# Two-layer audio tower with attention, expert gating, recurrent mixing and routing

A Trainium2 kernel in raw Bass, and a series of changes to it. Each change is traced through the code, then its result is given.

The 64 sequences are split into `C` = 4 chunks of `PP` = 8 pairs, and the two sequences of a pair lie in the two 64-partition halves with `T` = 45 tokens each. `schedule` builds one list, `ORDER`, of (step, index, chunk) entries, and the tensor, vector, scalar and gpsimd queues each walk that list and issue their share of every step. Each chunk owns a stretch of the SBUF tensor `arena`, addressed by slots that are reused over time, and two PSUM banks, `bank(c, 0)` and `bank(c, 1)`. The sync queue loads constants and routed weights and stores the output. Named semaphores order the engines: a step waits for the value in `COUNT`, the ordinal of an entry among the entries of its name.

## The inputs

The reference program's inputs, by name, type and shape:

~~~text
x: float32 [64, 375, 16]
L0_tok_W: float32 [64, 256]
L0_tok_b: float32 [64]
L0_tok_gamma: float32 [64]
L0_tok_beta: float32 [64]
L0_attn_Wq: float32 [64, 64]
L0_attn_Wk: float32 [32, 64]
L0_attn_Wv: float32 [32, 64]
L0_attn_Wo: float32 [64, 64]
L0_ffn_gate_w: float32 [64, 8]
L0_ffn_gate_b: float32 [8]
L0_ffn_W1: float32 [8, 64, 128]
L0_ffn_b1: float32 [8, 128]
L0_ffn_W2: float32 [8, 128, 64]
L0_ffn_b2: float32 [8, 64]
L1_attn_x_mix: float32 [6, 64]
L1_attn_W_r: float32 [64, 64]
L1_attn_W_k: float32 [64, 64]
L1_attn_W_v: float32 [64, 64]
L1_attn_W_o: float32 [64, 64]
L1_attn_A_w: float32 [64, 64]
L1_attn_B_w: float32 [64, 64]
L1_attn_b_w: float32 [64]
L1_attn_A_a: float32 [64, 64]
L1_attn_B_a: float32 [64, 64]
L1_attn_b_a: float32 [64]
L1_attn_A_g: float32 [64, 128]
L1_attn_B_g: float32 [128, 64]
L1_attn_k_k: float32 [64]
L1_attn_k_a: float32 [64]
L1_attn_r_k: float32 [64]
L1_attn_gn_w: float32 [64]
L1_attn_gn_b: float32 [64]
L1_ffn_route_id: int32 [64]
L1_ffn_Wi: float32 [128, 64]
L1_ffn_bi: float32 [128]
L1_ffn_Wr: float32 [2, 16, 128, 128]
L1_ffn_br: float32 [2, 16, 128]
L1_ffn_Ws: float32 [2, 1, 128, 128]
L1_ffn_bs: float32 [2, 1, 128]
L1_ffn_Wo: float32 [64, 128]
L1_ffn_bo: float32 [64]
~~~

## The kernel

This version passes the check below. Parts that the changes do not touch are left out, as marked.

~~~python
import numpy as np
import concourse.bass as bass
from concourse import mybir
from contextlib import ExitStack
B, S_IN, F_IN = 64, 375, 16
PATCH, STRIDE, D = 16, 8, 64
T = (S_IN - PATCH) // STRIDE + 1
NH, NKV, HD = 8, 4, 8
E, HID = 8, 128
NR = 16
NL = 2
C = 4
PP = B // 2 // C
W = PP * T
LEVELS = (2, 4, 8, 16)
DECAY = -0.6065306597126334
SS_SCALE = 2.0 ** 20
NEG = -1.0e30
GROUPS = [
    [("tokA", 64), ("tokB", 64), ("mean", 128), ("vecs", 36)],
    [("wq", 128), ("wqr", 128), ("wk", 128), ("wkr", 128), ("wv", NKV * HD), ("cosq", T), ("sinq", T),
     ("cosk", T), ("sink", T), ("headmask", NH), ("identf", 128), ("identd", T), ("wo", 128)],
# ... lines 23 to 28 left out
COL, GROUP_OF, N_CONST = {}, {}, 0
GROUP_RANGE = []
# ... lines 31 to 37 left out
VECS = ["tok_b", "gamma", "beta", "b_w", "b_a", "k_k", "k_a", "r_k", "gn_w", "gn_b", "bi", "bo",
        "eps_ln", "eps_gn", "zero", "ten_ln2", "mix0", "mix1", "mix2", "mix3", "mix4", "mix5", "eidx", "shared",
        "cw_mid", "cw_low", "rb_mid", "rb_low", "feat0", "feat1", "tok0", "tok1", "tok", "early0", "early1"]
H_, N_ = 0, W
def slot(i):
    return i * W
QBD_, KX_, VD_ = 5 * W, 8 * W, 16 * W
PB_ = VD_ + PP * 2 * NKV * 18
PT_ = PB_ + 512
XT_ = PT_ + 512
CH = T // 1 + 1
M4_, L_, TT_, U_, Y_ = slot(11), slot(9), slot(3), slot(19), slot(3)
KR_, X_, VT_, LT_, TB_, SA_ = ((slot(1), slot(17)), (slot(5), slot(7)), (slot(1), slot(17)), (slot(10), slot(15)),
                               (slot(5), slot(7)), (slot(5), slot(19)))
WG1_ = slot(19) + PP * D
ARENA = WG1_ + 2 * PP * 128
CW_ = slot(13) + 160
SEMS = """rb_steps r_steps g_steps cst0 cst1 cst2 cst3 cst4 cst_bf ids psum0 init oneka rb_split
r_id r_oh wsI
tok_mm tok_y h0 ln_mean ln_xc ln_sq ln_var ln_log ln_rs ln_out
q_mm q_mul q_sum q_bd k_mm k_mul k_sum kx v_mm vd s_mm s_max s_sub s_exp pt_mm pt_ev pv_mm o_rec att
attT_mm attT wo_mm h1
gate_mm g_sub g_exp cw cwT_mm c_hi c_r c_mid cwT b2_mm b2_add
hid_mm gelu y_mm cwb y_mul acc
delta xi rk_mm rk vw_mm vw aw_mm aw_aa aw_sg ab_mm ab g_hid g_sig gg_mm gg cs ep em kk0 kk_sq kk_mm kk_cl kk_ln kk_rs
kk bt0 bt tk kp kt kr1 krr krb bon0 bon_mm bon vt_mm vt
m_mm m_ev lv1 tt1 ltb ttb lt32 sab x_mm x_ev t_mm t_ev u_mm u_ev y_mm2 y_ev z_mm z_ev w_mm sa o_mm o_ev
gn_a gn_b2 gn_g ro_mm h3 f_mm f_relu r_mm r_relu fo_mm fo out_done""".split()
LNS = ["lt", "l1", "l2", "l3", "gn", "l4"]
SEMS += [f"x{c}" for c in range(C)] + [f"wg{l}_{c}" for l in range(NL) for c in range(C)]
def schedule():
    order = []
    def stage(*steps):
        for name, i in steps:
            order.extend((name, i, c) for c in range(C))
    def norm(k):
        stage(("mean", k), ("var", k))
    stage(("tok", 0))
    norm(0)
    norm(1)
    stage(("q", 0), ("k", 0), ("v", 0), ("s", 0), ("e", 0))
    for i in range(PP):
        for c in range(C):
            order.append(("t", i, c))
            if i < PP - 1:
                order.append(("s", i + 1, c))
            order.append(("pv", i, c))
            if i < PP - 1:
                order.append(("e", i + 1, c))
    stage(("attT", 0), ("wo", 0))
    norm(2)
    stage(("gate", 0))
    order.append(("top2", 0, 0))
    stage(("cwT", 0), ("cw2", 0), ("b2", 0))
    for i in range(E):
        stage(("hid", i), ("y", i))
    norm(3)
    stage(("rk", 0), ("vw", 0), ("aw", 0), ("ab", 0), ("gh", 0), ("gg", 0), ("kk", 0), ("bon", 0), ("m", 0), ("m", 1),
          ("vt", 0))
    for i in range(len(LEVELS)):
        stage(("lx", i), ("lt", i))
# ... lines 99 to 104 left out
ORDER = schedule()
COUNT = {}
for _name, _i, _c in ORDER:
    COUNT[_name, _i, _c] = 1 + sum(1 for key in COUNT if key[0] == _name)
def audio_tower(nc, xT, consts, masks_bf, route, wr, out):
    fp32, bf16, i32 = mybir.dt.float32, mybir.dt.bfloat16, mybir.dt.int32
    ALU, ACT, AX = mybir.AluOpType, mybir.ActivationFunctionType, mybir.AxisListType
    ctx = ExitStack()
    with ctx:
        def sb(name, shape, dt):
            return ctx.enter_context(nc.sbuf_tensor(name, shape, dt))
        sem = {n: ctx.enter_context(nc.semaphore(n)) for n in SEMS}
        K = sb("K", [128, N_CONST], fp32)
        KB = sb("KB", [128, 128 + T + E * 128], bf16)
        arena = sb("arena", [128, C, ARENA], fp32)
        WG0 = sb("WG0", [128, B, 128], fp32)
        rid = sb("rid", [1, B], i32)
        ride = sb("ride", [1, B], i32)
        ridb = sb("ridb", [3 * (NR + 1), B], i32)
        oneh = sb("oneh", [3 * (NR + 1), B], bf16)
        rb_split = sb("rb_split", [3 * (NR + 1), 2, NL * 128], bf16)
        smax = sb("smax", [128, C, NH], fp32)
        orec = sb("orec", [128, C, NH], fp32)
        oneka = sb("oneka", [128, 1], fp32)
        PS = ctx.enter_context(nc.psum_tensor("PS", [128, 2 * C, 512], fp32))
        def k(name, lo=0, hi=None, p0=0, p1=128):
            o, w = COL[name]
            return K[p0:p1, o + lo:o + (w if hi is None else hi)]
        def vec(name):
            o = COL["vecs"][0] + VECS.index(name)
            return K[:, o:o + 1]
        def a(c, off, n=W, p0=0, p1=128):
            return arena[p0:p1, c, off:off + n]
        def pair(ap, t=T):
            return ap.rearrange("q (p t) -> q p t", t=t)
        def bank(c, b, n=W, lo=0, p0=0, p1=128):
            return PS[p0:p1, 2 * c + b, lo:lo + n]
        def both(c, n=W):
            return PS[:, 2 * c:2 * c + 2, 0:n]
        def over_pairs(ap, n=PP):
            return ap.unsqueeze(1).broadcast_to([ap.shape[0], n, ap.shape[1]])
        def half(c, off, j, lo, n, rows=T):
            return arena[64 * j:64 * j + rows, c, off + lo:off + lo + n]
        def halves(ap):
            return ap.rearrange("q (b w) -> q b w", b=2)
        def to_bank(c, b, n, j, i, rows):
            return PS[64 * j:64 * j + rows, 2 * c + b, n * i:n * i + n]
        def m2(c):
            return a(c, M4_, 4 * W).rearrange("q (p u t) -> q p u t", u=4, t=T)[:, :, 2, :]
        def gate(r, n=C * PP * E):
            return a(0, slot(14) + C * PP * E * r, n)
        def part_bf(c, i):
            return a(c, slot(i), W // 2).bitcast(bf16)
        rtmp = a(0, ARENA - 4 * B, 4 * B, 0, 1).rearrange("q (r b) -> q r b", b=B)
        identb, maskb, selb = KB[:, 0:128], KB[:, 128:128 + T], KB[:, 128 + T:]
        LN_EXP = "natural_log_exp_and_others"
        NORM_SLOTS = {p: (slot(2), slot(3)) for p in LNS}
# ... lines 162 to 164 left out
        def _(sp):
            def load_consts(g):
                lo, hi = GROUP_RANGE[g]
                sp.dma_start(K[:, lo:hi], consts[:, lo:hi]).then_inc(sem[f"cst{g}"], 16)
# ... lines 169 to 174 left out
            sp.dma_start(rid[:], route[0:1, :]).then_inc(sem["ids"], 16)
            sp.dma_start(ridb[:], route[0:1, :].broadcast_to([3 * (NR + 1), B])).then_inc(sem["ids"], 16)
            for g in (2, 3, 4):
                load_consts(g)
# ... lines 179 to 188 left out
                            dst = WG0[:, 2 * PP * c + n, :] if l == 0 else a(c, WG1_ + 128 * n, 128)
                            sp.dma_start(dst, wr[:, bass.ds(e * 128 + l * (NR + 1) * 128, 128)]).then_inc(
                                sem[f"wg{l}_{c}"], 16)
            for c in range(C):
                sp.wait_ge(sem["fo"], c + 1)
                sp.dma_start(out[:, c * W:(c + 1) * W], a(c, slot(6))).then_inc(sem["out_done"], 16)
            sp.wait_ge(sem["out_done"], 16 * C)
        @block.gpsimd
        def _(pool):
            g = nc.gpsimd
            for c in range(C):
                g.memset(a(c, QBD_, 3 * W), 0.0)
                g.memset(a(c, PB_, 512), 1.0)
                g.memset(a(c, VD_, PP * 2 * NKV * 18), 0.0).then_inc(sem["init"], 1)
            pool.wait_ge(sem["cst4"], 16)
            pool.wait_ge(sem["cst1"], 16)
            for l in range(NL):
                ws = k("Ws", 128 * l, 128 * l + 128)
                g.tensor_tensor(ws, ws, k("identf"), ALU.add).then_inc(sem["wsI"], 1)
            for name, i, c in ORDER:
                n = COUNT[name, i, c]
                if name == "q":
                    pool.wait_ge(sem["q_mul"], n)
                    g.tensor_tensor(a(c, slot(2)), a(c, slot(2)), a(c, slot(3)), ALU.add).then_inc(sem["q_sum"], 1)
                elif name == "k":
                    pool.wait_ge(sem["k_mul"], n)
# ... lines 215 to 221 left out
                elif name == "y":
                    pool.wait_ge(sem["y_mul"], n)
                    if i:
                        pool.wait_ge(sem["acc"], COUNT["y", i - 1, c])
                    g.tensor_tensor(a(c, H_), a(c, H_), a(c, slot(3 + i % 2)), ALU.add).then_inc(sem["acc"], 1)
                elif name == "kk":
                    pool.wait_ge(sem["kk"], n)
                    g.tensor_tensor(a(c, slot(5)), a(c, slot(3)), a(c, slot(15)), ALU.mult).then_inc(sem["bt0"], 1)
                    pool.wait_ge(sem["bt0"], n)
                    g.tensor_tensor(a(c, slot(5)), a(c, slot(5)), a(c, slot(14)), ALU.mult).then_inc(sem["bt"], 1)
                    pool.wait_ge(sem["kp"], n)
                    g.tensor_tensor(a(c, slot(7)), a(c, slot(10)), a(c, slot(14)), ALU.mult).then_inc(sem["kt"], 1)
                    g.tensor_tensor(a(c, slot(12)), a(c, slot(9)), a(c, slot(13)), ALU.mult).then_inc(sem["krr"], 1)
                elif name == "m":
                    pool.wait_ge(sem["m_ev"], n)
# ... lines 237 to 251 left out
        def _(act):
            s = nc.scalar
            loaded = [None]
            def tables(name):
                if loaded[0] != name:
                    s.preload_act_table_set(name)
                    loaded[0] = name
            tables(LN_EXP)
            act.wait_ge(sem["cst0"], 16)
            for name, i, c in ORDER:
# ... lines 262 to 269 left out
                elif name == "var":
# ... lines 271 to 273 left out
                    s.activation(a(c, sq), bank(c, 1), ACT.Ln,
                                 bias=vec("eps_gn" if LNS[i] == "gn" else "eps_ln")).then_inc(sem["ln_log"], 1)
                    act.wait_ge(sem["ln_log"], n)
                    s.activation(a(c, sq), a(c, sq), ACT.Exp, scale=-0.5).then_inc(sem["ln_rs"], 1)
                elif name == "q":
                    if c == 0:
                        act.wait_ge(sem["init"], C)
                    act.wait_ge(sem["q_sum"], n)
                    for j in range(2):
# ... lines 283 to 286 left out
                elif name == "e":
                    pb = a(c, PB_, 512).rearrange("q (h t) -> q h t", t=64)[:, :, 0:T]
                    tables(LN_EXP)
                    act.wait_ge(sem["s_sub"], COUNT["s", i, c])
                    s.activation(pb, pb, ACT.Exp).then_inc(sem["s_exp"], 1)
                elif name == "t":
# ... lines 293 to 308 left out
                elif name == "hid":
                    tables("gelu_and_others")
                    act.wait_ge(sem["hid_mm"], n)
                    s.activation(halves(a(c, slot(6), 2 * W)), both(c), ACT.Gelu,
                                 bias=k("b1", i, i + 1)).then_inc(sem["gelu"], 1)
                elif name == "y":
                    act.wait_ge(sem["y_mm"], n)
# ... lines 316 to 351 left out
                elif name == "bon":
                    act.wait_ge(sem["krr"], n)
                    for j in range(2):
                        kr = a(c, KR_[j], 2 * W).rearrange("q (p u t) -> q p u t", u=2, t=T)
                        last = s.activation(kr[:, :, 1, :], pair(a(c, slot(12))), ACT.Copy, scale=vec(f"feat{j}"))
                    last.then_inc(sem["krb"], 1)
                elif name == "m":
                    act.wait_ge(sem["m_ev"], n)
# ... lines 360 to 363 left out
                elif name == "vt":
                    act.wait_ge(sem["vt_mm"], n)
                    for j in range(2):
                        last = s.activation(a(c, VT_[j], 512), bank(c, 0, 512), ACT.Copy, scale=vec(f"tok{j}"))
                    last.then_inc(sem["vt"], 1)
                elif name == "lt" and i == len(LEVELS) - 1:
                    act.wait_ge(sem["t_ev"], n)
# ... lines 371 to 396 left out
                elif name == "r":
                    act.wait_ge(sem["r_mm"], n)
                    s.activation(halves(a(c, slot(4 if i == 0 else 2), 2 * W)), both(c), ACT.Relu).then_inc(
                        sem["r_relu"], 1)
        @block.vector
        def _(dve):
# ... lines 403 to 408 left out
            def route_ids():
                rows = 3 * (NR + 1)
                dve.wait_ge(sem["ids"], 32)
                v.tensor_scalar(rtmp[:, 0, :], rid[:], 0.0, None, ALU.is_ge).then_inc(sem["r_steps"], 1)
                v.tensor_scalar(rtmp[:, 1, :], rid[:], float(NR - 1), None, ALU.is_le).then_inc(sem["r_steps"], 1)
                v.tensor_scalar(rtmp[:, 2, :], rid[:], float(-NR), None, ALU.add).then_inc(sem["r_steps"], 1)
                v.tensor_scalar(oneh[:], ridb[:], vec("eidx")[0:rows, :], vec("shared")[0:rows, :],
                                ALU.is_equal, ALU.max).then_inc(sem["r_oh"], 1)
                dve.wait_ge(sem["r_steps"], 2)
                v.tensor_tensor(rtmp[:, 3, :], rtmp[:, 0, :], rtmp[:, 1, :], ALU.mult).then_inc(sem["r_steps"], 1)
                dve.wait_ge(sem["r_steps"], 4)
                v.tensor_tensor(rtmp[:, 0, :], rtmp[:, 3, :], rtmp[:, 2, :], ALU.mult).then_inc(sem["r_steps"], 1)
                dve.wait_ge(sem["r_steps"], 5)
                v.tensor_scalar(ride[:], rtmp[:, 0, :], float(NR), None, ALU.add).then_inc(sem["r_id"], 1)
                dve.wait_ge(sem["cst4"], 16)
                rb = k("Rb", 0, NL * 128, 0, rows)
                hi, out_ = rb_split[:, 0, :], rb_split[:, 1, :]
                v.tensor_copy(hi, rb).then_inc(sem["rb_steps"], 1)
                dve.wait_ge(sem["rb_steps"], 1)
                v.scalar_tensor_tensor(out=rb, in0=hi, scalar=vec("rb_mid")[0:rows, :], in1=rb, op0=ALU.mult,
                                       op1=ALU.add).then_inc(sem["rb_steps"], 1)
                dve.wait_ge(sem["rb_steps"], 2)
                v.tensor_copy(hi, rb).then_inc(sem["rb_steps"], 1)
                dve.wait_ge(sem["rb_steps"], 3)
                v.scalar_tensor_tensor(out=out_, in0=hi, scalar=vec("rb_low")[0:rows, :], in1=rb, op0=ALU.mult,
                                       op1=ALU.add).then_inc(sem["rb_split"], 1)
            small = PP * E
            for name, i, c in ORDER:
# ... lines 437 to 442 left out
                elif name == "var":
# ... lines 444 to 455 left out
                    if LNS[i] == "l3":
                        d, x = pair(a(c, slot(2))), pair(a(c, N_))
                        dve.wait_ge(sem["ln_out"], n)
                        v.tensor_tensor(d[:, :, 1:T], x[:, :, 0:T - 1], x[:, :, 1:T], ALU.subtract)
                        v.tensor_scalar(d[:, :, 0:1], x[:, :, 0:1], -1.0, None, ALU.mult).then_inc(sem["delta"], 1)
                        dve.wait_ge(sem["delta"], c + 1)
                        for u in range(6):
# ... lines 463 to 468 left out
                    d0, d1 = (slot(2), slot(3)) if name == "q" else (slot(4), PT_)
                    dve.wait_ge(sem[f"{name}_mm"], n)
                    v.tensor_tensor(pair(a(c, d0)), pair(bank(c, 0)), over_pairs(k(f"cos{name}")), ALU.mult)
                    v.tensor_tensor(pair(a(c, d1)), pair(bank(c, 1)), over_pairs(k(f"sin{name}")),
                                    ALU.mult).then_inc(sem[f"{name}_mul"], 1)
                elif name == "v":
                    if c == 0:
                        dve.wait_ge(sem["init"], C)
                    dve.wait_ge(sem["v_mm"], n)
                    for hh in range(2):
                        r0, r1 = 64 * hh, 64 * hh + 64
                        ones = a(c, VD_, PP * 2 * NKV * 18, r0, r1).rearrange("q (r u) -> q r u", u=18)
                        v.tensor_copy(ones[:, :, 9 * hh + 8], vec("tok")[r0:r1, :].broadcast_to([64, PP * 2 * NKV]))
                        for j in range(2):
                            vd = a(c, VD_, PP * 2 * NKV * 18, r0, r1).rearrange("q (p j g u) -> q p j g u", j=2, g=NKV,
                                                                                u=18)
                            last = v.tensor_scalar(vd[:, :, j, :, 9 * hh:9 * hh + HD],
                                                   bank(c, j, PP * NKV * HD, 0, r0, r1).rearrange(
                                                       "q (p g d) -> q p g d", g=NKV, d=HD), vec("tok")[r0:r1, :], None,
                                                   ALU.mult)
                    last.then_inc(sem["vd"], 1)
                    if c == 0:
                        route_ids()
                elif name == "s":
                    sc = bank(c, 0).rearrange("q (h t) -> q h t", t=T)
                    dve.wait_ge(sem["s_mm"], n)
                    v.tensor_reduce(smax[:, c, :], sc, AX.X, ALU.max).then_inc(sem["s_max"], 1)
                    dve.wait_ge(sem["s_max"], n)
                    v.tensor_tensor(a(c, PB_, 512).rearrange("q (h t) -> q h t", t=64)[:, :, 0:T], sc,
                                    smax[:, c, :].unsqueeze(2).broadcast_to([128, NH, T]),
                                    ALU.subtract).then_inc(sem["s_sub"], 1)
                elif name == "pv":
                    o = bank(c, 1, 512).rearrange("q (g u) -> q g u", g=NKV)[:, :, T:T + 18].rearrange(
                        "q g (h u) -> q g h u", u=HD + 1)
                    rec = orec[:, c, :].rearrange("q (g h) -> q g h", h=2).unsqueeze(3)
                    dve.wait_ge(sem["pv_mm"], n)
                    v.reciprocal(rec, o[:, :, :, HD:HD + 1]).then_inc(sem["o_rec"], 1)
                    dve.wait_ge(sem["o_rec"], n)
                    v.tensor_tensor(a(c, slot(2) + i * D, D).rearrange("q (g h d) -> q g h d", h=2, d=HD),
                                    o[:, :, :, 0:HD], rec.broadcast_to([128, NKV, 2, HD]), ALU.mult).then_inc(sem["att"], 1)
                elif name == "wo":
                    dve.wait_ge(sem["wo_mm"], n)
                    v.tensor_tensor(a(c, H_), a(c, H_), bank(c, 1), ALU.add).then_inc(sem["h1"], 1)
                elif name == "top2":
                    dve.wait_ge(sem["cst2"], 16)
                    dve.wait_ge(sem["gate_mm"], C)
                    steps = [0]
                    def step(instruction):
                        steps[0] += 1
                        instruction.then_inc(sem["g_steps"], 1)
                        dve.wait_ge(sem["g_steps"], steps[0])
                    def rows(r):
                        return gate(r).rearrange("q (r e) -> q r e", e=E)
                    def chunks(ap):
                        return ap.rearrange("q (c p e) -> q c p e", c=C, e=E)
                    def wide(ap):
                        return ap.unsqueeze(2).broadcast_to([128, C * PP, E])
# ... lines 526 to 549 left out
                        def thrice(r):
                            return gate(r)[:, cc * small:(cc + 1) * small].rearrange(
                                "q (p e) -> q p e", e=E).unsqueeze(2).broadcast_to([128, PP, 3, E])
# ... lines 553 to 562 left out
                elif name == "b2":
                    dve.wait_ge(sem["b2_mm"], n)
                    v.tensor_tensor(a(c, H_), a(c, H_), bank(c, 0), ALU.add).then_inc(sem["b2_add"], 1)
                elif name == "y":
                    dve.wait_ge(sem["cwb"], n)
                    if i >= 2:
                        dve.wait_ge(sem["acc"], COUNT["y", i - 2, c])
                    v.tensor_tensor(a(c, slot(3 + i % 2)), bank(c, 0), a(c, slot(8)), ALU.mult).then_inc(sem["y_mul"], 1)
                elif name == "rk":
# ... lines 572 to 574 left out
                    dve.wait_ge(sem["rk"], n)
                    v.tensor_scalar(a(c, slot(3)), a(c, slot(10)), vec("k_k"), None, ALU.mult).then_inc(sem["kk0"], 1)
                elif name == "aw":
                    dve.wait_ge(sem["aw_mm"], n)
# ... lines 579 to 582 left out
                elif name == "kk":
# ... lines 584 to 587 left out
                    v.tensor_scalar(a(c, slot(12)), a(c, slot(15)), vec("k_a"), oneka[:], ALU.mult,
                                    ALU.add).then_inc(sem["tk"], 1)
                    dve.wait_ge(sem["tk"], n)
                    v.tensor_tensor(a(c, slot(10)), a(c, slot(10)), a(c, slot(12)), ALU.mult).then_inc(sem["kp"], 1)
                    dve.wait_ge(sem["kp"], n)
                    v.scalar_tensor_tensor(out=a(c, slot(8)), in0=a(c, slot(9)), scalar=vec("r_k"), in1=a(c, slot(10)),
                                           op0=ALU.mult, op1=ALU.mult).then_inc(sem["bon0"], 1)
                    dve.wait_ge(sem["kk_rs"], n)
                    v.tensor_tensor(a(c, slot(3)), a(c, slot(3)), a(c, slot(4)), ALU.mult).then_inc(sem["kk"], 1)
                    dve.wait_ge(sem["kk"], n)
                    for j in range(2):
                        kr = a(c, KR_[j], 2 * W).rearrange("q (p u t) -> q p u t", u=2, t=T)
# ... lines 600 to 602 left out
                        last = v.tensor_scalar(kr[:, :, 0, 0:1], pair(a(c, slot(3)))[:, :, 0:1], vec(f"feat{j}"), None,
                                               ALU.mult)
                    last.then_inc(sem["kr1"], 1)
                elif name == "bon":
                    dve.wait_ge(sem["bon_mm"], n)
                    v.scalar_tensor_tensor(out=a(c, slot(8)), in0=bank(c, 1), scalar=float(D), in1=a(c, slot(11)),
                                           op0=ALU.mult, op1=ALU.mult).then_inc(sem["bon"], 1)
                elif name == "m":
                    dve.wait_ge(sem["m_mm"], n)
# ... lines 612 to 620 left out
                elif name == "lx":
# ... lines 622 to 624 left out
                    v.tensor_tensor(x.rearrange("q j (p t) -> q j p t", t=T),
                                    pair(bank(c, 0)).unsqueeze(1).broadcast_to([128, 2, PP, T]),
                                    level.unsqueeze(2).broadcast_to([128, 2, PP, T]), ALU.mult).then_inc(sem["x_ev"], 1)
                elif name == "lt":
                    dve.wait_ge(sem["t_mm"], n)
# ... lines 630 to 635 left out
                elif name == "w":
                    dve.wait_ge(sem["w_mm"], n)
                    v.tensor_tensor(a(c, Y_, 512), a(c, Y_, 512), bank(c, 1, 512), ALU.subtract).then_inc(sem["sa"], 1)
                    dve.wait_ge(sem["sa"], 2 * n - 1)
                    v.tensor_scalar(a(c, SA_[1], 512), a(c, Y_, 512), vec("tok1"), None, ALU.mult).then_inc(sem["sa"], 1)
                elif name == "ro":
                    dve.wait_ge(sem["ro_mm"], n)
# ... lines 643 to 648 left out
        def _(pe):
            def mm(o, l, r, start=True, stop=True):
                return nc.tensor.matmul(o, l, r, start=start, stop=stop)
            def m4(c, p, u):
                return a(c, M4_ + (4 * p + u) * T, T)
            def tt(c, p, u):
                return a(c, TT_ + (2 * p + u) * T, T)
# ... lines 656 to 658 left out
            for name, i, c in ORDER:
# ... lines 660 to 673 left out
                elif name == "var":
                    pe.wait_ge(sem["ln_sq"], COUNT["mean", i, c])
                    mm(bank(c, 1), k("mean"), a(c, NORM_SLOTS[LNS[i]][1])).then_inc(sem["ln_var"], 1)
                elif name == "q":
                    if c == 0:
                        pe.wait_ge(sem["cst1"], 16)
                    pe.wait_ge(sem["ln_out"], COUNT["var", 1, c])
                    mm(bank(c, 0), k("wq"), a(c, N_))
                    mm(bank(c, 1), k("wqr"), a(c, N_)).then_inc(sem["q_mm"], 1)
# ... lines 683 to 693 left out
                elif name == "s":
                    if i == 0:
                        if c == 0:
                            pe.wait_ge(sem["cst_bf"], 16)
                        pe.wait_ge(sem["kx"], c + 1)
                        pe.wait_ge(sem["q_bd"], c + 1)
                        pe.wait_ge(sem["vd"], c + 1)
                    else:
                        pe.wait_ge(sem["s_sub"], COUNT["s", i - 1, c])
                    mm(bank(c, 0).rearrange("q (h t) -> q h t", t=T), identb,
                       maskb.unsqueeze(1).broadcast_to([128, NH, T]), stop=False)
                    mm(bank(c, 0), a(c, QBD_ + 128 * i, 128), a(c, KX_ + i * W), start=False).then_inc(sem["s_mm"], 1)
                elif name == "t":
                    pe.wait_ge(sem["s_exp"], COUNT["e", i, c])
                    if i:
                        pe.wait_ge(sem["att"], COUNT["pv", i - 1, c])
                    for g in range(NKV):
                        last = nc.tensor.transpose(bank(c, 1, 128, 128 * g), a(c, PB_ + 128 * g, 128), k("identf"))
                    last.then_inc(sem["pt_mm"], 1)
                elif name == "pv":
                    pe.wait_ge(sem["pt_ev"], COUNT["t", i, c])
                    for g in range(NKV):
                        for j in range(2):
                            last = mm(bank(c, 1, 18, 128 * g + T, 64 * j, 64 * j + T),
                                      a(c, PT_ + 128 * g + 64 * j, T, 0, 64 + T),
                                      a(c, VD_ + ((i * 2 + j) * NKV + g) * 18, 18, 0, 64 + T))
                    last.then_inc(sem["pv_mm"], 1)
                elif name == "attT":
                    pe.wait_ge(sem["att"], COUNT["pv", PP - 1, c])
                    for p, j in pairs:
                        last = mm(bank(c, 0, T, p * T, 64 * j, 64 * j + 64), half(c, slot(2), j, p * D, D),
                                  k("identd", 0, T, 64 * j, 64 * j + T))
                    last.then_inc(sem["attT_mm"], 1)
                elif name == "wo":
                    pe.wait_ge(sem["attT"], n)
                    mm(bank(c, 1), k("wo"), a(c, slot(4))).then_inc(sem["wo_mm"], 1)
                elif name == "gate":
                    if c == 0:
                        pe.wait_ge(sem["cst2"], 16)
                    pe.wait_ge(sem["ln_out"], COUNT["var", 2, c])
                    for p, j in pairs:
                        last = mm(to_bank(c, 0, E, j, p, T), half(c, N_, j, p * T, T, 64), k("gw", 0, E, 64 * j, 64 * j + 64))
                    last.then_inc(sem["gate_mm"], 1)
                elif name == "cwT":
                    pe.wait_ge(sem["cw"], n)
                    for p, j in pairs:
                        last = mm(to_bank(c, 1, T, j, p, 3 * E), half(c, CW_, j, 3 * p * E, 3 * E), k("identd", 0, T, 64 * j, 64 * j + T))
                    last.then_inc(sem["cwT_mm"], 1)
                elif name == "b2":
                    pe.wait_ge(sem["c_r"], n)
                    mm(bank(c, 0), k("b2"), a(c, slot(5))).then_inc(sem["b2_mm"], 1)
                elif name == "hid":
                    if i == 0:
                        pe.wait_ge(sem["b2_add"], c + 1)
                    else:
                        pe.wait_ge(sem["y_mul"], COUNT["y", i - 1, c])
                    for j in range(2):
                        last = mm(bank(c, j), k("w1", i * HID, i * HID + HID, 64 * j, 64 * j + 64), half(c, N_, j, 0, W, 64))
                    last.then_inc(sem["hid_mm"], 1)
                elif name == "y":
                    if i == 0:
                        pe.wait_ge(sem["cwT"], n)
                    pe.wait_ge(sem["gelu"], n)
                    for j in range(2):
                        mm(bank(c, 0, W, 0, 64 * j, 64 * j + 64), k("w2", i * D, i * D + D), a(c, slot(6 + j)))
                    mm(bank(c, 1), selb[:, i * 128:i * 128 + 128], part_bf(c, 12)).then_inc(sem["y_mm"], 1)
                elif name == "rk":
                    if c == 0:
                        pe.wait_ge(sem["cst3"], 16)
                    pe.wait_ge(sem["xi"], 6 * n)
                    mm(bank(c, 0), k("Wr"), a(c, slot(3)))
                    mm(bank(c, 1), k("Wk"), a(c, slot(5))).then_inc(sem["rk_mm"], 1)
                elif name == "vw":
                    pe.wait_ge(sem["rk"], n)
                    mm(bank(c, 0), k("Wvf"), a(c, slot(6)))
# ... lines 769 to 790 left out
                elif name == "bon":
                    pe.wait_ge(sem["bon0"], n)
                    pe.wait_ge(sem["kk_cl"], n)
                    mm(bank(c, 1), k("mean"), a(c, slot(8))).then_inc(sem["bon_mm"], 1)
                elif name == "m":
                    if i == 0:
                        for ready in ("bt", "kt", "krb", "kr1", "bon"):
                            pe.wait_ge(sem[ready], COUNT["kk", 0, c])
                    else:
                        pe.wait_ge(sem["m_ev"], COUNT["m", 0, c])
                    for q in range(PP // 2):
                        p = i * PP // 2 + q
# ... lines 803 to 810 left out
                elif name == "vt":
                    pe.wait_ge(sem["m_ev"], COUNT["m", 1, c])
                    for p, j in pairs:
                        last = mm(to_bank(c, 0, D, j, p, T), half(c, slot(6), j, p * T, T, 64),
                                  k("Wvt", 0, D, 64 * j, 64 * j + 64))
                    last.then_inc(sem["vt_mm"], 1)
                elif name == "lx":
                    if i == 0:
                        pe.wait_ge(sem["tt1"], COUNT["m", 1, c])
                        pe.wait_ge(sem["ltb"], COUNT["m", 1, c])
                        pe.wait_ge(sem["vt"], COUNT["vt", 0, c])
                    else:
                        pe.wait_ge(sem["t_ev"], COUNT["lt", i - 1, c])
                    for p, j in pairs:
                        last = mm(to_bank(c, 0, T, j, p, T), a(c, LT_[j] + p * T, T), tt(c, p, 0))
# ... lines 826 to 841 left out
                elif name == "u":
                    pe.wait_ge(sem["t_ev"], COUNT["lt", len(LEVELS) - 1, c])
                    for p, j in pairs:
                        last = mm(to_bank(c, 0, D, j, p, T), m4(c, p, 0), a(c, VT_[j] + p * D, D))
# ... lines 846 to 876 left out
                elif name == "f":
                    if c == 0:
# ... lines 879 to 881 left out
                        pe.wait_ge(sem["wsI"], NL)
                    pe.wait_ge(sem["ln_out"], COUNT["var", 5, c])
                    for j in range(2):
                        last = mm(bank(c, j), k("Wi", 0, 128, 64 * j, 64 * j + 64), half(c, N_, j, 0, W, 64))
                    last.then_inc(sem["f_mm"], 1)
                elif name == "r":
                    if i == 0:
                        pe.wait_ge(sem["f_relu"], c + 1)
                    else:
                        pe.wait_ge(sem["r_relu"], COUNT["r", 0, c])
                    pe.wait_ge(sem[f"wg{i}_{c}"], 16 * 2 * PP)
                    src = slot(2 if i == 0 else 4)
# ... lines 894 to 903 left out
                elif name == "fo":
                    pe.wait_ge(sem["r_relu"], COUNT["r", 1, c])
                    for j in range(2):
                        last = mm(bank(c, 0, W, 0, 64 * j, 64 * j + 64), k("WoT"), a(c, slot(2 + j)))
                    last.then_inc(sem["fo_mm"], 1)
def shape_constants():
# ... lines 910 to 914 left out
    cos = np.tile(np.cos(emb).T, (2 * NH, 1)).astype(np.float32)
    sin = np.tile(np.sin(emb).T, (2 * NH, 1)).astype(np.float32)
    sign = np.tile(np.where(np.arange(HD) < HD // 2, -1.0, 1.0), 2 * NH)[:, None].astype(np.float32)
# ... lines 918 to 926 left out
    z["desc"] = np.tile(float(E) - np.arange(E)[None, :], (128, 1))
    z["reset"] = np.tile((np.arange(W) % T != 0)[None, :], (128, 1))
# ... lines 929 to 944 left out
def kernel(**inputs):
# ... lines 946 to 951 left out
    def bd(m):
        o = np.zeros((128, 2 * m.shape[1]), np.float32)
        o[:64, :m.shape[1]] = m
        o[64:, m.shape[1]:] = m
        return o
    def dup(m):
        return np.concatenate([m, m], 0)
# ... lines 959 to 962 left out
    cst.update(
        tokA=wt[:, :128].T, tokB=wt[:, 128:].T, wq=bd(wq.T), wqr=bd(wq[rot].T), wk=bd(wk.T), wkr=bd(wk[rot].T),
        wv=dup(inp["L0_attn_Wv"].T), wo=bd(inp["L0_attn_Wo"].T), gw=dup(inp["L0_ffn_gate_w"]),
        gb=np.tile(inp["L0_ffn_gate_b"][None], (128, 1)), b1=inp["L0_ffn_b1"].T,
# ... lines 967 to 992 left out
    vecs[:, VECS.index("eps_gn")] = D * 1e-5
    vecs[:, VECS.index("ten_ln2")] = 10.0 * np.log(2.0)
    row = np.arange(128)
    vecs[:, VECS.index("eidx")] = row % (NR + 1)
    vecs[:, VECS.index("shared")] = row % (NR + 1) == NR
    vecs[:, VECS.index("cw_mid")] = -1.0 * (row % 64 // E >= 1)
    vecs[:, VECS.index("cw_low")] = -1.0 * (row % 64 // E >= 2)
    vecs[:, VECS.index("rb_mid")] = -1.0 * (row // (NR + 1) >= 1)
    vecs[:, VECS.index("rb_low")] = -1.0 * (row // (NR + 1) >= 2)
    for j in range(2):
        for n, rows in (("feat", D), ("tok", T), ("early", 32)):
            vecs[64 * j:64 * j + rows, VECS.index(f"{n}{j}")] = 1
    vecs[:, VECS.index("tok")] = row % 64 < T
    cst["vecs"] = vecs
    packed = np.zeros((128, N_CONST), np.float32)
    for n, (o, w) in COL.items():
        packed[:cst[n].shape[0], o:o + w] = cst[n]
    x = inp["x"][:, :CH * STRIDE].reshape(2, C, PP, CH, STRIDE * F_IN)
    xT = np.ascontiguousarray(x.transpose(4, 1, 0, 2, 3).reshape(128, C, 2 * PP * CH))
    wr = np.zeros((128, NL, NR + 1, 128), np.float32)
    wr[:, :, :NR] = inp["L1_ffn_Wr"].transpose(3, 0, 1, 2)
    arrays = {
        "xT": xT, "consts": packed, "masks_bf": np.ascontiguousarray(bf.astype(ml_dtypes.bfloat16)),
        "route": np.ascontiguousarray(inp["L1_ffn_route_id"].reshape(1, B)), "wr": wr.reshape(128, -1),
    }
    nc = _bacc.Bacc("TRN2", target_bir_lowering=False, num_devices=1)
    args = [nc.dram_tensor(n, v.shape, _mybir.dt.from_np(v.dtype), kind="ExternalInput").ap() for n, v in arrays.items()]
    args.append(nc.dram_tensor("out", (128, C * W), _mybir.dt.float32, kind="ExternalOutput").ap())
# ... lines 1021 to 1025 left out
~~~

## The check

Each version is built for the chip and then run in the instruction-level simulator with its race detector on. The run must end, and the outputs must be finite and agree with the reference within bounds. A version can fail by a data race (a PSUM bank conflict among them), a semaphore race, a deadlock, NaN or inf, wrong values, a read of memory that it has not written, or a refusal by the build. The simulator fills memory that was never written with NaN and refuses most reads of bytes that still belong to an earlier tile.

## Change 1, to the kernel above

~~~diff
--- before.py
+++ after.py
@@ -82,8 +82,10 @@
             if i < PP - 1:
                 order.append(("s", i + 1, c))
             order.append(("pv", i, c))
-            if i < PP - 1:
-                order.append(("e", i + 1, c))
+            if i < PP - 1 and c:
+                order.append(("e", i + 1, c - 1))
+        if i < PP - 1:
+            order.append(("e", i + 1, C - 1))
     stage(("attT", 0), ("wo", 0))
     norm(2)
     stage(("gate", 0))
~~~

Each `e` step for pair `i + 1` is moved behind the `pv` step of the next chunk, with the last chunk's placed after the loop over chunks. Two things are to be checked: whether every `COUNT` of an `e` step still matches the order of the `s_exp` increments, and whether no engine, following the new `ORDER`, waits on work queued behind a wait that depends on it.

The stage before the loop puts `e` of pair 0 in chunk order. In each pass from `i` = 0 to 6 the entries at c = 1, 2, 3 add chunks 0, 1, 2, and the line after the inner loop adds chunk 3. That makes 4 + 7 · 4 = 32 entries, and `COUNT["e", i, c]` is 4i + c + 1. The scalar engine increments `s_exp` once per entry in that order, so the wait in `t` names its own pair and chunk.

An `e` of (i + 1, c - 1) waits for `s_sub` of the `s` entry appended one chunk earlier. `t` of (i, c) waits for `e` of (i, c) and `pv` of (i - 1, c), both appended earlier. `s` of pair i + 1 waits for `s` of pair i, and `pv` waits for its own `t`. Each of these waits points to an earlier entry of `ORDER`, so no circle forms.

`PB_` is rewritten by `s` only after `s_mm`, behind the transposes of `t`; matmuls complete in program order (the Trainium skill, "TensorE: Matmul & The Clock Gate"). The later exponential still precedes the next `t`.

Verdict: it passes the check.

Result: the version passed the check.

## Change 2, to the kernel above

~~~diff
--- before.py
+++ after.py
@@ -478,7 +478,7 @@
                     for hh in range(2):
                         r0, r1 = 64 * hh, 64 * hh + 64
                         ones = a(c, VD_, PP * 2 * NKV * 18, r0, r1).rearrange("q (r u) -> q r u", u=18)
-                        v.tensor_copy(ones[:, :, 9 * hh + 8], vec("tok")[r0:r1, :].broadcast_to([64, PP * 2 * NKV]))
+                        v.memset(ones[:, :, 9 * hh + 8:9 * hh + 9], 1.0)
                         for j in range(2):
                             vd = a(c, VD_, PP * 2 * NKV * 18, r0, r1).rearrange("q (p j g u) -> q p j g u", j=2, g=NKV,
                                                                                 u=18)
~~~

The sum columns of `VD_` are now set by a memset to 1.0 over all 64 rows of each half, where a copy of `vec("tok")` filled them before. Two things are to be checked: whether rows `T` to 63 of `PT_` add nothing to the denominators that `pv` forms, and whether the memset's slice covers the same columns as the old copy.

`g.memset(a(c, PB_, 512), 1.0)` fills `PB_`, and `s` and `e` write only columns `0:T` of each 64-wide head block. Columns 45 to 63 of a block therefore stay 1.0. `t` transposes 128 columns at a time, two head blocks, so rows 45 to 63 of `PT_` hold 1.0. `pv` contracts over rows 0 to `64 + T` - 1 = 108 of `PT_` and `VD_`, which includes rows 45 to 63 of the lower half but none of rows 109 to 127.

In those 19 rows `vec("tok")` is 0 because of `row % 64 < T`, while the memset writes 1.0. Column 8, the sum column of `hh` = 0, thus gains 19 · 1.0. The value columns are still multiplied by `vec("tok")`, so the numerators gain nothing. With the maximum subtracted, a true denominator lies between 1 and 45, so an excess of 19 shrinks the output of every head with `hh` = 0.

The slice `9 * hh + 8:9 * hh + 9` is one element wide and addresses the same 64 columns, 18 apart, as the copy did. Only the values in rows `T` to 63 of each half differ, and the attention values come out wrong.

Verdict: it gives wrong values.

Result: the version gave wrong values.

~~~text
output 0 (64, 45, 64): relative error 1.306e-01 (under 2e-2 is asked for); farthest at (45, 0, 45): -0.2264699637889862 for -4.1319684982299805
~~~

## Change 3, to the kernel above

~~~diff
--- before.py
+++ after.py
@@ -81,7 +81,7 @@
             order.append(("t", i, c))
             if i < PP - 1:
                 order.append(("s", i + 1, c))
-            order.append(("pv", i, c))
+            order.append(("pvb" if i % 2 else "pva", i, c))
             if i < PP - 1:
                 order.append(("e", i + 1, c))
     stage(("attT", 0), ("wo", 0))
@@ -124,7 +124,7 @@
         oneh = sb("oneh", [3 * (NR + 1), B], bf16)
         rb_split = sb("rb_split", [3 * (NR + 1), 2, NL * 128], bf16)
         smax = sb("smax", [128, C, NH], fp32)
-        orec = sb("orec", [128, C, NH], fp32)
+        orec = sb("orec", [128, C, 2 * NH], fp32)
         oneka = sb("oneka", [128, 1], fp32)
         PS = ctx.enter_context(nc.psum_tensor("PS", [128, 2 * C, 512], fp32))
         def k(name, lo=0, hi=None, p0=0, p1=128):
@@ -198,8 +198,7 @@
             g = nc.gpsimd
             for c in range(C):
                 g.memset(a(c, QBD_, 3 * W), 0.0)
-                g.memset(a(c, PB_, 512), 1.0)
-                g.memset(a(c, VD_, PP * 2 * NKV * 18), 0.0).then_inc(sem["init"], 1)
+                g.memset(a(c, VD_, PP * 2 * NKV * 18 + 512), 0.0).then_inc(sem["init"], 1)
             pool.wait_ge(sem["cst4"], 16)
             pool.wait_ge(sem["cst1"], 16)
             for l in range(NL):
@@ -478,14 +477,13 @@
                     for hh in range(2):
                         r0, r1 = 64 * hh, 64 * hh + 64
                         ones = a(c, VD_, PP * 2 * NKV * 18, r0, r1).rearrange("q (r u) -> q r u", u=18)
-                        v.tensor_copy(ones[:, :, 9 * hh + 8], vec("tok")[r0:r1, :].broadcast_to([64, PP * 2 * NKV]))
+                        v.memset(ones[:, :, 9 * hh + 8:9 * hh + 9], 1.0)
                         for j in range(2):
                             vd = a(c, VD_, PP * 2 * NKV * 18, r0, r1).rearrange("q (p j g u) -> q p j g u", j=2, g=NKV,
                                                                                 u=18)
-                            last = v.tensor_scalar(vd[:, :, j, :, 9 * hh:9 * hh + HD],
-                                                   bank(c, j, PP * NKV * HD, 0, r0, r1).rearrange(
-                                                       "q (p g d) -> q p g d", g=NKV, d=HD), vec("tok")[r0:r1, :], None,
-                                                   ALU.mult)
+                            last = v.tensor_copy(vd[:, :, j, :, 9 * hh:9 * hh + HD],
+                                                 bank(c, j, PP * NKV * HD, 0, r0, r1).rearrange(
+                                                     "q (p g d) -> q p g d", g=NKV, d=HD))
                     last.then_inc(sem["vd"], 1)
                     if c == 0:
                         route_ids()
@@ -497,15 +495,14 @@
                     v.tensor_tensor(a(c, PB_, 512).rearrange("q (h t) -> q h t", t=64)[:, :, 0:T], sc,
                                     smax[:, c, :].unsqueeze(2).broadcast_to([128, NH, T]),
                                     ALU.subtract).then_inc(sem["s_sub"], 1)
-                elif name == "pv":
-                    o = bank(c, 1, 512).rearrange("q (g u) -> q g u", g=NKV)[:, :, T:T + 18].rearrange(
-                        "q g (h u) -> q g h u", u=HD + 1)
-                    rec = orec[:, c, :].rearrange("q (g h) -> q g h", h=2).unsqueeze(3)
+                elif name == "pvb":
+                    o = bank(c, 0, 2 * NH * 9, W).rearrange("q (r u) -> q r u", u=9)
                     dve.wait_ge(sem["pv_mm"], n)
-                    v.reciprocal(rec, o[:, :, :, HD:HD + 1]).then_inc(sem["o_rec"], 1)
+                    v.reciprocal(orec[:, c, :].unsqueeze(2), o[:, :, HD:HD + 1]).then_inc(sem["o_rec"], 1)
                     dve.wait_ge(sem["o_rec"], n)
-                    v.tensor_tensor(a(c, slot(2) + i * D, D).rearrange("q (g h d) -> q g h d", h=2, d=HD),
-                                    o[:, :, :, 0:HD], rec.broadcast_to([128, NKV, 2, HD]), ALU.mult).then_inc(sem["att"], 1)
+                    v.tensor_tensor(a(c, slot(2) + (i - 1) * D, 2 * D).rearrange("q (r d) -> q r d", d=HD),
+                                    o[:, :, 0:HD], orec[:, c, :].unsqueeze(2).broadcast_to([128, 2 * NH, HD]),
+                                    ALU.mult).then_inc(sem["att"], 1)
                 elif name == "wo":
                     dve.wait_ge(sem["wo_mm"], n)
                     v.tensor_tensor(a(c, H_), a(c, H_), bank(c, 1), ALU.add).then_inc(sem["h1"], 1)
@@ -705,21 +702,23 @@
                     mm(bank(c, 0), a(c, QBD_ + 128 * i, 128), a(c, KX_ + i * W), start=False).then_inc(sem["s_mm"], 1)
                 elif name == "t":
                     pe.wait_ge(sem["s_exp"], COUNT["e", i, c])
-                    if i:
-                        pe.wait_ge(sem["att"], COUNT["pv", i - 1, c])
                     for g in range(NKV):
                         last = nc.tensor.transpose(bank(c, 1, 128, 128 * g), a(c, PB_ + 128 * g, 128), k("identf"))
                     last.then_inc(sem["pt_mm"], 1)
-                elif name == "pv":
+                elif name in ("pva", "pvb"):
                     pe.wait_ge(sem["pt_ev"], COUNT["t", i, c])
+                    if i >= 2 and i % 2 == 0:
+                        pe.wait_ge(sem["att"], COUNT["pvb", i - 1, c])
                     for g in range(NKV):
                         for j in range(2):
-                            last = mm(bank(c, 1, 18, 128 * g + T, 64 * j, 64 * j + T),
+                            col = W + (i % 2) * NH * 9 + 18 * g
+                            last = mm(PS[64 * j:64 * j + T, 2 * c, col:col + 18],
                                       a(c, PT_ + 128 * g + 64 * j, T, 0, 64 + T),
                                       a(c, VD_ + ((i * 2 + j) * NKV + g) * 18, 18, 0, 64 + T))
-                    last.then_inc(sem["pv_mm"], 1)
+                    if name == "pvb":
+                        last.then_inc(sem["pv_mm"], 1)
                 elif name == "attT":
-                    pe.wait_ge(sem["att"], COUNT["pv", PP - 1, c])
+                    pe.wait_ge(sem["att"], COUNT["pvb", PP - 1, c])
                     for p, j in pairs:
                         last = mm(bank(c, 0, T, p * T, 64 * j, 64 * j + 64), half(c, slot(2), j, p * D, D),
                                   k("identd", 0, T, 64 * j, 64 * j + T))
@@ -1002,7 +1001,6 @@
     for j in range(2):
         for n, rows in (("feat", D), ("tok", T), ("early", 32)):
             vecs[64 * j:64 * j + rows, VECS.index(f"{n}{j}")] = 1
-    vecs[:, VECS.index("tok")] = row % 64 < T
     cst["vecs"] = vecs
     packed = np.zeros((128, N_CONST), np.float32)
     for n, (o, w) in COL.items():
~~~

The `pv` step becomes `pva` and `pvb`, which put two pairs' sums beside the scores in `bank(c, 0)` for one evacuation, with `PB_` padding zeroed and the `tok` mask dropped. Two things are to be checked: whether scores and sums share that bank with every access ordered, and whether the padding rows `T` to 63 leave everything read later correct and finite.

Scores fill columns 0 to 359 of `bank(c, 0)`, and the sums take columns 360 to 503, so both fit in 512. The tensor queue runs `t` of pair 0, `s` of pair 1, then `pva` of pair 0. For chunk 0 that `s` brings `s_mm` to 5, on which the vector engine reads the whole score area twice before it increments `s_sub`. `pva` waits only for `pt_ev` at 1; its `att` wait needs `i >= 2`. `pt_ev` belongs to the transposes in `bank(c, 1)`.

No wait puts that `s_sub` before `pva`, so its matmuls write partitions 0 to 44 and 64 to 108 of `bank(0, 0)` while the vector engine may be reading it. Disjoint columns do not help: the Trainium skill, "PSUM — Partial Sum Buffer", makes bank and quadrant the unit of collision.

Zeros in rows `T` to 63 of `PT_` add nothing to the denominators. The reciprocal, however, reads 128 partitions, 38 of which neither `pva` nor `pvb` writes. Its first use is in `pvb` of pair 1, so the unordered access at pair 0 is met first.

Verdict: it fails with a data race.

Result: the version failed with a data race.

~~~text
PsumBankConflict: PSUM bank conflict (core 0): DVE READ(PS) and the earlier PE WRITE(PS) both use PSUM bank 0, partitions 0-31, and nothing orders them: the earlier instruction is PE instruction #197 and engine DVE is only synchronized with PE instructions through #190. Two engines may not access one 2048-byte PSUM bank within the same 32-partition quadrant at the same time, reads included and whether or not their bytes overlap (here partitions 0-44 on PE and 0-127 on DVE): the bank is one single-ported RAM per partition and the hardware does not arbitrate. On trn2 the NEFF runs to completion and NRT reports TRAINIUM_NC_ERROR_TYPE_PSUM_COLLISION (NRT_EXEC_COMPLETED_WITH_ERR, code 1004), a colliding read can return corrupted data and a colliding Activation or DVE write is mostly dropped; measured for every pairing of a PE write, an Activation read or write and a DVE read or write in one block, clean across quadrants and across banks. Order the two with a semaphore wait, or put them on different banks. (neuron-cc's scheduler fences such pairs, in a pass concourse does not run; Tile serializes the accesses to each PSUM bank.)
[cut]
~~~
